# A change to a kernel

A Trainium2 kernel in raw Bass. Each change is traced through the code before it is run; then its result is given, and at the end why.

## The kernel

This version passes the check below. Parts that the changes do not touch are left out, as marked.

~~~python
from contextlib import ExitStack
import concourse.bass as bass
from concourse import mybir
F32 = mybir.dt.float32
F16 = mybir.dt.float16
BF16 = mybir.dt.bfloat16
ALU = mybir.AluOpType
ACT = mybir.ActivationFunctionType
AX_X = mybir.AxisListType.X
P = 128
D = 256
DC = D // P
TOK = 2048
NT = TOK // P
SEQ = 1024
# ... lines 16 to 19 left out
GTOK = GT * P
BANK = 512
HPG = 4
# ... lines 23 to 28 left out
HD0, HEADS0, NEAR = 16, 16, 8
BLOCKS = P // NEAR
MIXES = NT // 2
CHUNK = 8
class Att:
    def __init__(self, heads, kv_heads, causal):
        self.heads, self.kv, self.causal = heads, kv_heads, causal
        self.hd = D // heads
        self.row = 64 if self.hd == 16 else 32
        self.step = self.row if causal else 2 * self.row
        self.qkw = HPG * self.row
        self.tiles = self.qkw // P
        self.groups = heads // HPG
        self.iters = BATCH * self.groups
        self.vh = HPG if kv_heads == heads else 1
        self.scale = float(self.hd) ** -0.5
        self.kvw = kv_heads * self.hd
        self.cols = D + 2 * self.kvw
# ... lines 47 to 53 stand in the diff
        assert self.uses % 2 == 0
    def at(self, g, t):
        if self.causal:
            return g * (GT * 1024) + t * 1024
        return g * (GT * 1024) + (t // 2 * 2048 + t % 2 * self.row)
    def v_at(self, g, t):
        if self.causal:
            return g * (GT * self.kvw) + t * self.kvw
# ... lines 62 to 67 stand in the diff
    def diagonal(self, s):
        h, k = self.sets[s]
# ... lines 70 to 76 stand in the diff
def before(j, n, ring):
    if j >= ring:
        return ring
    last = max(k for k in range(n) if k % ring == j % ring)
    return j + n - last
class Phase:
    def __init__(self, kind, layer, at):
        self.kind, self.layer, self.at = kind, layer, at
        self.att = ATTS[layer]
        self.nb = HID[layer] // P
        n, a = {}, self.att
        if kind in ("ffn", "qkv"):
            n.update(stats_done=GROUPS, var_ready=GROUPS, eps_done=GROUPS, rstd_ready=GROUPS, xn_ready=GROUPS,
                     xt_ready=DC * GROUPS, xh_ready=DC * GROUPS, xl_ready=DC * GROUPS)
        if kind == "ffn":
# ... lines 92 to 94 left out
            n["u_done" if layer == 0 else "bias_added"] = self.nb * GROUPS if layer == 0 else GROUPS
        if kind == "qkv":
            n.update(qkv_ready=NT, hi_ready=NT, qkv_free=NT, dup_done=NT)
            if a.vh == 1:
# ... lines 99 to 105 stand in the diff
            n.update(y_ready=GROUPS, resid=GROUPS)
# ... lines 107 to 113 stand in the diff
        self.n = n
        self.after = {**at, **{k: at.get(k, 0) + v for k, v in n.items()}}
    def __getitem__(self, name):
        return self.at.get(name, 0)
CREDIT = {"down_done": 8, "t_ready": 8, "qkv_free": 2, "pv_done": 2, "p_ready": 4}
def plan():
    phases, at = [], dict(CREDIT)
    for kind, layer in [("ffn", 0), ("qkv", 0), ("mix", 0), ("out", 0), ("ffn", 0),
                        ("ffn", 1), ("qkv", 1), ("att", 1), ("proj", 1), ("ffn", 1)]:
        phases.append(Phase(kind, layer, at))
        at = phases[-1].after
    return phases
def macaron_kernel(nc, x, apart, fc0, down0, fc1, down1, b1, b2, qkv0, wo0, qkv1, wo1, out):
    phases = plan()
    with ExitStack() as ctx:
        def sb(name, cols, dt):
            return ctx.enter_context(nc.sbuf_tensor(name, [P, cols], dt))
        def ps(name, cols):
            return ctx.enter_context(nc.psum_tensor(name, [P, cols], F32))
        def sem(name):
            return ctx.enter_context(nc.semaphore(name))
        def view(t, at, *dims):
            return bass.AP(t, at, [[t.shape[1], P], *[list(d) for d in dims]])
        def view16(t, at, *dims):
            full = t[:, :].bitcast(F16)
            return bass.AP(full.tensor, at, [[t.shape[1] * 2, P], *[list(d) for d in dims]])
        X = sb("X", NT * D, F32)
        QA = sb("QA", NT * 1024, F16)
        KA = sb("KA", NT * 1024, F16)
        VS = sb("VS", NT * D + P // 4, F32)
# ... lines 144 to 150 stand in the diff
        ON = sb("ON", ST_ * HPG * 16, F32)
        RD = sb("RD", ST_ * HPG, F32)
        NM = sb("NM", ST_ * HPG, F32)
        work = sb("work", 5120, F32)
        PR = [work[:, k * HPG * BANK:(k + 1) * HPG * BANK] for k in range(2)]
        XN = work[:, 0:GT * D]
        XH = work[:, 1024:1536].bitcast(F16)
        XL = work[:, 1536:2048].bitcast(F16)
        T = [work[:, 2048 + k * BANK:2048 + (k + 1) * BANK] for k in range(2)]
        U = [work[:, 3072 + k * BANK:3072 + (k + 1) * BANK] for k in range(2)]
        UH = [work[:, 4096 + k * 256:4096 + (k + 1) * 256].bitcast(F16) for k in range(2)]
        UL = [work[:, 4608 + k * 256:4608 + (k + 1) * 256].bitcast(F16) for k in range(2)]
# ... lines 163 to 170 left out
        identb = sb("identb", P, BF16)
        maskb = sb("maskb", P, BF16)
# ... lines 173 to 185 left out
        MT = [sb(f"MT{k}", P, BF16) for k in range(2)]
        two = sb("two", HD0, F16)
        A = ps("A", 2 * BANK)
        B = ps("B", 2 * BANK)
        C = ps("C", 4 * BANK)
        slots = [A, B]
# ... lines 192 to 199 stand in the diff
            quant.append((w, QA[:, :].bitcast(F32)[:, off:off + n], dst))
            off += n
        off, split = 0, []
        for w, dst in ((qkv0, wqkv[0]), (wo0, wo[0]), (qkv1, wqkv[1]), (wo1, wo[1])):
            n = DC * w.shape[1]
            split.append((w, KA[:, :].bitcast(F32)[:, off:off + n], dst))
# ... lines 206 to 208 left out
        def _(sp):
            def tiles(dram, g):
# ... lines 211 to 217 left out
            for g in range(GROUPS):
                sp.dma_start(view(X, g * GT * D, (D, GT), (1, D)), tiles(x, g)).then_inc(x_in, 16)
            for g in range(GROUPS):
                sp.wait_ge(s["resid"], phases[-1]["resid"] + g + 1)
                sp.dma_start(tiles(out, g), view(X, g * GT * D, (D, GT), (1, D))).then_inc(out_done, 16)
            sp.wait_ge(out_done, 16 * GROUPS)
        @block.tensor
        def _(pe):
            def transposes(k, g):
                pe.wait_ge(s["xn_ready"], k["xn_ready"] + g + 1)
                for c in range(DC):
                    for t in range(GT):
                        mm = pe.transpose(A[:, c * BANK + t * P:c * BANK + (t + 1) * P],
                                          XN[:, t * D + c * P:t * D + (c + 1) * P], ident[:, :])
                    mm.then_inc(s["xt_ready"], 1)
            def ffn(k):
                W, V, nb, hid = up[k.layer], down[k.layer], k.nb, HID[k.layer]
                def hidden(g, j):
                    pe.wait_ge(s["t_ready"], k["t_ready"] + g * nb + j - before(j, nb, 4) + 1)
                    for c in range(DC):
                        if j == 0:
                            pe.wait_ge(s["xl_ready"], k["xl_ready"] + g * DC + c + 1)
                        for n, part in enumerate((XH, XL)):
                            mm = pe.matmul(C[:, j % 4 * BANK:(j % 4 + 1) * BANK],
# ... lines 242 to 244 left out
                    mm.then_inc(s["h_ready"], 1)
                def to_model(g, j):
# ... lines 247 to 249 left out
                    for t in range(GT):
                        for n, part in enumerate((UH[j % 2], UL[j % 2])):
                            mm = pe.matmul(B[:, t * D:(t + 1) * D], part[:, t * P:(t + 1) * P],
# ... lines 253 to 255 left out
                    mm.then_inc(s["down_done"], 1)
# ... lines 257 to 268 left out
            def qkv(k):
                a = k.att
                Wh, Wl = wqkv[k.layer]
                def group(g, last):
                    for t in range(GT):
# ... lines 274 to 276 left out
                        for lo in range(0, a.cols, BANK):
                            w, o = min(BANK, a.cols - lo), t % 2 * 2 * BANK + lo
                            for c in range(DC):
                                for n, (p, q) in enumerate(((XH, Wh), (XH, Wl), (XL, Wh))):
                                    mm = pe.matmul(C[:, o:o + w], p[:, c * GTOK + t * P:c * GTOK + (t + 1) * P],
                                                   q[:, c * a.cols + lo:c * a.cols + lo + w],
                                                   start=(c == 0 and n == 0), stop=(c == DC - 1 and n == 2))
                        mm.then_inc(s["qkv_ready"], 1)
# ... lines 285 to 290 left out
            def att(k):
                a = k.att
                nset, nmax = len(a.sets), len(a.maxes)
                def slot(n, i):
                    return slots[(n if i is None else a.lead + n) % 2]
                def slots_free(i):
                    pe.wait_ge(s["copied"], k["copied"] + i * 3 + 3)
                    pe.wait_ge(s["on_ready"], k["on_ready"] + i)
                def turn(src, i, dst):
                    b = i // a.groups
                    at = b * (ST_ * 1024) + (i % a.groups) * a.qkw
                    at = at if isinstance(at, int) else pe.snap(at)
                    for p in range(a.tiles):
                        for t in range(ST_):
# ... lines 305 to 332 stand in the diff
                def score(i, par, x, h):
                    st = x * HPG + h
                    pe.wait_ge(s["p_ready"], k["p_ready"] + i * (HPG * nset) + st - before(st, HPG * nset, 3) + 1)
# ... lines 336 to 349 stand in the diff
                    lo = a.first(x)
                    if x == 0:
                        pe.wait_ge(s["v_ready"], k["v_ready"] + i + 1)
                    if kt == 0:
                        pe.wait_ge(s["o_out"], k["o_out"] + i * 2 + qh)
                    pe.wait_ge(s["p_ready"], k["p_ready"] + i * (HPG * nset) + HPG * (x + 1))
                    for h in range(HPG):
                        v = (kt * a.vh + h % a.vh) * 32
                        mm = pe.matmul(C[32 * h:32 * h + 32, 3 * BANK + lo:4 * BANK], VG[par][:, v:v + 32],
                                       PR[x % 2][:, h * BANK + lo:(h + 1) * BANK],
                                       start=(kt == 0), stop=a.half_ends(x), skip_group_check=True,
                                       tile_position=(0, 32 * h))
                    mm.then_inc(s["pv_done"], 1)
                def half(i, par, more):
                    slots_free(i)
                    m = 0
# ... lines 366 to 372 stand in the diff
                            while more and m < goal:
                                maximum(i + 1, 1 - par, m, slot(2 + m, i))
                                m += 1
# ... lines 376 to 378 left out
                    if more:
                        pe.wait_ge(s["m_written"], k["m_written"] + i + 2)
                    pe.wait_ge(s["o_out"], k["o_out"] + i * 2 + 2)
                    dst = slot(a.uses - 2 if more else 0, i)
                    for t in range(ST_):
                        mm = pe.transpose(dst[:, t * P:(t + 1) * P], OT[:, t * P:(t + 1) * P], ident[:, :])
                    mm.then_inc(s["slot_full"], 1)
# ... lines 386 to 393 left out
                pe.wait_ge(s["m_written"], k["m_written"] + 1)
# ... lines 395 to 401 left out
            def mix(k):
                def turn(seen, src, w, step):
                    at = w * (step * HEADS0)
                    for h in range(HEADS0):
# ... lines 406 to 418 stand in the diff
                    for u in range(2):
                        for r in range(BLOCKS):
                            mm = pe.matmul(A[:, u * BANK + r * HD0:u * BANK + (r + 1) * HD0],
                                           QT1[32 * u:32 * u + 32, r * P:(r + 1) * P], two[32 * u:32 * u + 32, :],
                                           start=(r == 0), stop=True, skip_group_check=True)
# ... lines 424 to 438 stand in the diff
                    pe.wait_ge(s["maxed"], k["maxed"] + w * 4 + 4)
                    pe.transpose(B[0:2 * BLOCKS, 0:P], NM[:, :], ident[:, :]).then_inc(s["b_full"], 1)
                def score(w, par, c):
                    if c == 0:
                        pe.wait_ge(s["m_ready"], k["m_ready"] + w + 1)
                    pe.wait_ge(s["p_ready"], k["p_ready"] + w * 4 + c)
# ... lines 445 to 456 stand in the diff
                    if c == 0:
                        pe.wait_ge(s["v_ready"], k["v_ready"] + w + 1)
                    if c % 2 == 0:
                        pe.wait_ge(s["o_out"], k["o_out"] + w * 2 + c // 2)
                    pe.wait_ge(s["p_ready"], k["p_ready"] + w * 4 + c + 1)
                    for n in range(CHUNK):
                        q, o = n % 4, 2 * BANK + (c % 2 * 2 + n // 4) * P
                        v = (c * CHUNK + n) * 32
                        mm = pe.matmul(C[32 * q:32 * q + 32, o:o + P], VG[par][:, v:v + 32],
                                       PR[c % 2][:, n * P:(n + 1) * P], start=(c % 2 == 0 and n < 4), stop=True,
                                       skip_group_check=True, tile_position=(0, 32 * q))
                    mm.then_inc(s["pv_done"], 1)
                def turn_sums(w, u):
                    pe.wait_ge(s["o_out"], k["o_out"] + w * 2 + u + 1)
                    pe.wait_ge(s["ol_ready"], k["ol_ready"] + w * 2 + u)
                    for n in range(4):
                        mm = pe.transpose(C[:, 3 * BANK + n * P:3 * BANK + (n + 1) * P],
                                          OT[:, u * BANK + n * P:u * BANK + (n + 1) * P], ident[:, :])
                    mm.then_inc(s["ot_full"], 1)
                def turn_out(w, u):
                    pe.wait_ge(s["on_ready"], k["on_ready"] + w * 2 + u + 1)
                    for c in range(DC):
                        mm = pe.transpose(C[:, 3 * BANK + c * P:3 * BANK + (c + 1) * P],
                                          ON[:, u * D + c * P:u * D + (c + 1) * P], ident[:, :])
                    mm.then_inc(s["on_turned"], 1)
# ... lines 482 to 525 left out
            def outward(k):
# ... lines 527 to 529 left out
                with pe.Fori(0, GROUPS) as g:
                    pe.wait_ge(s["resid"], k["resid"] + g)
                    for t in range(GT):
                        for c in range(DC):
                            for n, (p, q) in enumerate(((AH, Wh), (AH, Wl), (AL, Wh))):
                                mm = pe.matmul(B[:, t * D:(t + 1) * D], view(p, g * GTOK + (c * TOK + t * P), (1, P)),
                                               q[:, c * D:(c + 1) * D], start=(c == 0 and n == 0 and t % 2 == 0),
                                               stop=(c == DC - 1 and n == 2), skip_group_check=True)
                    mm.then_inc(s["y_ready"], 1)
            def proj(k):
                Wh, Wl = wo[k.layer]
                pe.wait_ge(s["ao_ready"], k["ao_ready"])
                with pe.Fori(0, GROUPS) as g:
                    for part, src in enumerate((AH, AL)):
                        for c in range(DC):
                            for t in range(GT):
                                o = part * 2 * BANK + c * GTOK + t * P
                                mm = pe.transpose(A[:, :].bitcast(F16)[:, o:o + P],
                                                  view(src, g * (GT * D) + (t * D + c * P), (1, P)), ident16[:, :])
                        mm.then_inc(s["at_ready"], 1)
# ... lines 550 to 552 left out
                    for t in range(GT):
                        for c in range(DC):
                            for n, (p, q) in enumerate(((XH, Wh), (XH, Wl), (XL, Wh))):
                                mm = pe.matmul(B[:, t * D:(t + 1) * D], p[:, c * GTOK + t * P:c * GTOK + (t + 1) * P],
                                               q[:, c * D:(c + 1) * D], start=(c == 0 and n == 0 and t % 2 == 0),
                                               stop=(c == DC - 1 and n == 2), skip_group_check=True)
                    mm.then_inc(s["y_ready"], 1)
            pe.wait_ge(const_ready, 8)
            pe.wait_ge(sums_ready, 1)
            pe.matmul(C[:, 0:4], ones[:, :], sums[:, :], start=True, stop=True).then_inc(tot_ready, 1)
            pe.wait_ge(w_ready, 1)
# ... lines 564 to 566 left out
        def _(act):
# ... lines 568 to 572 left out
            def ffn(k):
                def group(g, last):
                    for j in range(k.nb):
# ... lines 576 to 578 left out
                        src = C[:, j % 4 * BANK:(j % 4 + 1) * BANK]
                        if k.layer == 0:
                            nc.scalar.activation(T[j % 2], src, ACT.Relu, scale=RSCALE).then_inc(s["t_ready"], 1)
                        else:
                            nc.scalar.activation(T[j % 2], src, ACT.Gelu, bias=b1s[:, j:j + 1]).then_inc(s["t_ready"], 1)
# ... lines 584 to 593 left out
            def qkv(k):
                a = k.att
                def group(g, last):
                    for t in range(GT):
                        act.wait_ge(s["qkv_ready"], k["qkv_ready"] + g * GT + t + 1)
                        o = t % 2 * 2 * BANK
                        at, row = a.at(g, t), a.step * (HPG // a.vh)
# ... lines 601 to 604 left out
                        if k.layer == 0:
                            dst = view16(VS, a.v_at(g, t), (4 * a.hd, a.kv), (1, a.hd))
                        else:
                            dst = view(VS, a.v_at(g, t), (a.hd, a.kv), (1, a.hd))
                        nc.scalar.activation(dst, view(C, o + D + a.kvw, (a.hd, a.kv), (1, a.hd)), ACT.Copy,
                                             scale=1 / WSCALE).then_inc(s["hi_ready"], 1)
                    if not last:
                        split_high(k, g + 1)
                split_high(k, 0)
                act.wait_ge(pad_ready, 2 + k.layer)
                with act.Fori(0, GROUPS - 1) as g:
                    group(g, False)
                group(GROUPS - 1, True)
            def att(k):
                a = k.att
                nset = len(a.sets)
# ... lines 621 to 628 stand in the diff
                    act.wait_ge(s["pv_done"], k["pv_done"] + i * nset + x + 1)
                    if qh == 0:
                        act.wait_ge(s["slot_full"], k["slot_full"] + a.lead + i * a.uses)
                    nc.scalar.activation(OT[:, qh * BANK:(qh + 1) * BANK], C[:, 3 * BANK:4 * BANK],
                                         ACT.Copy).then_inc(s["o_out"], 1)
# ... lines 634 to 640 stand in the diff
                        for h in range(HPG):
                            st = x * HPG + h
                            b = st % 3
                            act.wait_ge(s["st_ready"], k["st_ready"] + i * (HPG * nset) + st + 1)
                            nc.scalar.activation(PR[x % 2][:, h * BANK + lo:(h + 1) * BANK],
                                                 C[:, b * BANK + lo:(b + 1) * BANK], ACT.Exp,
                                                 scale=a.scale).then_inc(s["p_ready"], 1)
                        if x and a.half_ends(x - 1):
                            drain(i, x - 1)
                    drain(i, nset - 1)
                    if more:
# ... lines 652 to 658 stand in the diff
                    half(i, 0, True)
                    half(i + 1, 1, True)
                half(a.iters - 2, 0, True)
                half(a.iters - 1, 1, False)
# ... lines 663 to 671 stand in the diff
                    nc.scalar.activation(PR[c % 2][:, 0:CHUNK * P], C[:, 0:CHUNK * P], ACT.Exp,
                                         scale=k.att.scale).then_inc(s["p_ready"], 1)
                def sums_out(w, u):
                    act.wait_ge(s["pv_done"], k["pv_done"] + w * 4 + 2 * u + 2)
                    act.wait_ge(s["ot_full"], k["ot_full"] + w * 2 + u - 1 + 1)
                    nc.scalar.activation(OT[:, u * BANK:(u + 1) * BANK], C[:, 2 * BANK:3 * BANK],
                                         ACT.Copy).then_inc(s["o_out"], 1)
                def high(w, u):
                    act.wait_ge(s["on_turned"], k["on_turned"] + w * 2 + u + 1)
                    t = w * 2 + u
                    at = (t // ST_) * SEQ + (t % ST_) * NEAR
                    for c in range(DC):
                        op = nc.scalar.activation(view(AH, at + c * TOK, (SEQ // HEADS0, HEADS0), (1, NEAR)),
                                                  view(C, 3 * BANK + c * P, (NEAR, HEADS0), (1, NEAR)), ACT.Copy)
                    op.then_inc(s["oh_ready"], 1)
# ... lines 687 to 696 stand in the diff
                    high(w, 0)
# ... lines 698 to 705 stand in the diff
                    half(w + 1, 1, True)
                half(MIXES - 2, 0, True)
                half(MIXES - 1, 1, False)
            def outward(k):
                pass
            def proj(k):
                with act.Fori(0, GROUPS) as g:
                    act.wait_ge(s["at_ready"], k["at_ready"] + g * 2 + 1)
                    nc.scalar.activation(XH, A[:, 0:BANK].bitcast(F16), ACT.Copy).then_inc(s["ah_copied"], 1)
            act.sem_inc(s["t_ready"], CREDIT["t_ready"])
            act.sem_inc(s["p_ready"], CREDIT["p_ready"])
            act.wait_ge(w_in, 16 * 11)
            for n, (_, src, dst) in enumerate(split):
                nc.scalar.activation(dst[0][:, :], src, ACT.Copy, scale=WSCALE).then_inc(high_done, 1)
# ... lines 720 to 722 left out
        def _(dve):
            def statistics(k, g):
# ... lines 725 to 728 left out
                dve.sem_inc(gate, 1)
# ... lines 730 to 810 left out
            def att(k):
                a = k.att
                nmax = len(a.maxes)
                def place(i, of_batch, of_group):
                    b = i // a.groups
                    at = b * of_batch + (i % a.groups) * of_group
                    return at if isinstance(at, int) else dve.snap(at)
# ... lines 818 to 824 stand in the diff
                def maxima(i, n0, full):
                    dve.wait_ge(s["m_written"], k["m_written"] + i)
                    for m in range(nmax):
                        maximum(i, m, full + m, slots[(n0 + m) % 2])
                    at = place(i, ST_ * 1024, a.qkw)
                    dve.wait_ge(s["maxed"], k["maxed"] + (i + 1) * nmax)
                    nm = view(NM, 0, (HPG, ST_), (1, HPG))
                    mh = view(QA, at + 3 * a.hd, (1024, ST_), (a.row, HPG))
                    nc.vector.tensor_copy(mh, nm).then_inc(s["mh_done"], 1)
                    dve.wait_ge(s["mh_done"], k["mh_done"] + i + 1)
                    nc.vector.tensor_tensor(view(QA, at + (3 * a.hd + 1), (1024, ST_), (a.row, HPG)), nm, mh,
                                            ALU.subtract).then_inc(s["m_written"], 1)
                def divide(i, n):
                    u = a.lead + n
                    dve.wait_ge(s["slot_full"], k["slot_full"] + i * a.uses + u + 1)
                    dve.wait_ge(s["ao_ready"], k["ao_ready"] + i)
                    src = slots[u % 2]
                    nc.vector.reciprocal(view(RD, 0, (HPG, ST_), (1, HPG)),
                                         view(src, a.hd, (P, ST_), (32, HPG))).then_inc(s["rd_done"], 1)
# ... lines 844 to 848 left out
                def half(i, more):
                    if more:
                        maxima(i + 1, a.lead + 2, k["slot_full"] + i * a.uses + a.lead + 3)
                    divide(i, a.uses - 2 if more else 0)
# ... lines 853 to 856 left out
                    half(i + 1, True)
                half(a.iters - 2, True)
                half(a.iters - 1, False)
# ... lines 860 to 867 stand in the diff
                    nc.vector.tensor_copy(view(VG[par], 0, (32 * BLOCKS, 2), (32, BLOCKS), (1, HD0)),
                                          view(A, 0, (BANK, 2), (HD0, BLOCKS), (1, HD0))).then_inc(s["v_ready"], 1)
                def maximum(w, c):
                    dve.wait_ge(s["b_full"], k["b_full"] + w * 5 + c + 1)
                    nc.vector.tensor_reduce(NM[:, c * CHUNK:(c + 1) * CHUNK], view(B, 0, (P, CHUNK), (1, P)), AX_X,
                                            ALU.max, negate=True).then_inc(s["maxed"], 1)
                def turned_m(w, par):
                    dve.wait_ge(s["b_full"], k["b_full"] + w * 5 + 5)
                    nc.vector.tensor_copy(MT[par][0:2 * BLOCKS, :], B[0:2 * BLOCKS, 0:P]).then_inc(s["m_ready"], 1)
# ... lines 877 to 912 left out
                dve.wait_ge(v_pad, 4)
# ... lines 914 to 928 left out
            def proj(k):
                with dve.Fori(0, GROUPS) as g:
                    dve.wait_ge(s["at_ready"], k["at_ready"] + g * 2 + 2)
                    nc.vector.tensor_copy(XL, A[:, BANK:2 * BANK].bitcast(F16)).then_inc(s["al_copied"], 1)
# ... lines 933 to 935 left out
            def step(op):
                steps[0] += 1
                op.then_inc(setup_step, 1)
                dve.wait_ge(setup_step, steps[0])
            dve.sem_inc(s["qkv_free"], CREDIT["qkv_free"])
# ... lines 941 to 958 left out
            for n, (_, src, dst) in enumerate(split):
                dve.wait_ge(high_done, n + 1)
                nc.vector.scalar_tensor_tensor(out=dst[1][:, :], in0=src, scalar=WSCALE, in1=dst[0][:, :],
                                               op0=ALU.mult, op1=ALU.subtract)
            nc.vector.tensor_scalar(b2h[:, :], b2h[:, :], 0.5, None, ALU.mult).then_inc(w_ready, 1)
# ... lines 964 to 967 left out
        def _(pool):
# ... lines 969 to 986 left out
            def qkv(k):
                a = k.att
                row = a.step * (HPG // a.vh)
# ... lines 990 to 1009 left out
            def att(k):
# ... lines 1011 to 1016 left out
                def group_v(i, par):
                    if not (isinstance(i, int) and i == 0):
                        pool.wait_ge(s["pv_done"], k["pv_done"] + (i - 1) * nset)
# ... lines 1020 to 1027 stand in the diff
                    w = HPG * a.hd
                    nc.gpsimd.tensor_copy(view(AH, at, (D, ST_), (1, w)), view(ON, 0, (w, ST_), (1, w)))\
                        .then_inc(s["ah_done"], 1)
# ... lines 1031 to 1039 stand in the diff
                    half(i + 1, 1, True)
                half(a.iters - 2, 0, True)
                half(a.iters - 1, 1, False)
            def mix(k):
# ... lines 1044 to 1046 left out
            def ones_of_v(layer):
                a = ATTS[layer]
                for n in range(2):
                    nc.gpsimd.memset(VG[n][:, :], 0.0).then_inc(v_pad, 1)
                pool.wait_ge(v_pad, 4 * layer + 2)
                for n in range(2):
                    nc.gpsimd.memset(view(VG[n], a.hd, (32, ST_ * a.vh)), 1.0).then_inc(v_pad, 1)
                pool.wait_ge(v_pad, 4 * layer + 4)
            def pads(layer):
                a = ATTS[layer]
                if layer == 1:
# ... lines 1058 to 1063 stand in the diff
                        .then_inc(pad_ready, 1)
                else:
                    for n, t in enumerate((QA, KA)):
                        op = nc.gpsimd.tensor_copy(view(t, 3 * a.hd, (a.row, NT * a.heads), (1, NEAR)),
                                                   view(aparts, n * NEAR, (0, NT * a.heads), (1, NEAR)))
                    op.then_inc(pad_ready, 1)
            def proj(k):
                pass
            pool.sem_inc(s["down_done"], CREDIT["down_done"])
            pool.sem_inc(s["pv_done"], CREDIT["pv_done"])
            for n, t in enumerate((ident, ident16, identb, maskb, maskt)):
# ... lines 1075 to 1093 left out
            pool.wait_ge(w_ready, 1)
            nc.gpsimd.memset(VS[:, NT * D:], 0.0).then_inc(pad_ready, 1)
# ... lines 1096 to 1124 left out
~~~

## The check

Each version is built for the chip and then run in the instruction-level simulator with its race detector on. The run must end, and the outputs must be finite and agree with the reference within bounds. A version can fail by a data race, a semaphore race, a deadlock, NaN or inf, wrong values, a read of memory that it has not written, or a refusal by the build. The simulator fills memory that was never written with NaN and refuses most reads of bytes that still belong to an earlier tile.

## Change 1, to the kernel above

~~~diff
--- before.py
+++ after.py
@@ -47,7 +47,7 @@
         self.sets = [(h, k) for h in range(2) for k in range(GT * (h + 1) if causal else ST_)]
         self.maxes = []
         for qt in range(ST_):
-            n = 2 if self.keys(qt) <= BANK else 1
+            n = min(HPG, 2 * BANK // self.width(qt))
             self.maxes += [(qt, list(range(h, h + n))) for h in range(0, HPG, n)]
         self.lead = 2 + len(self.maxes) + 1
         self.uses = self.lead + 1
@@ -62,6 +62,9 @@
         return g * (GT * 2 * D) + (t // 2 * 4 * D + t % 2 * 2 * self.hd)
     def keys(self, qt):
         return P * (qt + 1) if self.causal else SEQ
+    def width(self, qt):
+        w = self.keys(qt)
+        return w if BANK % w == 0 else -(-w // BANK) * BANK
     def first(self, s):
         h, k = self.sets[s]
         return max(0, (k - GT * h) * P) if self.causal else 0
@@ -70,7 +73,7 @@
         return self.causal and k >= GT * h
     def quota(self, s):
         n, last = len(self.maxes), len(self.sets) - 1
-        return min(n, -(-n * s // last))
+        return max(0, min(n, -(-n * (s - 1) // (last - 2))))
     def half_ends(self, s):
         return s + 1 == len(self.sets) or self.sets[s + 1][0] != self.sets[s][0]
 ATTS = (Att(HEADS0, HEADS0, False), Att(32, 8, True))
@@ -99,7 +102,7 @@
                 n["k_dup"] = NT
         if kind == "mix":
             w = MIXES
-            n.update(a_full=4 * w, q_turned=w, k_turned=w, v_turned=w, v_ready=w, b_full=5 * w, maxed=4 * w,
+            n.update(a_full=4 * w, q_turned=w, k_turned=w, k_turned_2=w, v_turned=w, v_ready=w, b_full=5 * w, maxed=4 * w,
                      m_ready=w, st_ready=4 * w, p_ready=4 * w, pv_done=4 * w, o_out=2 * w, ot_full=2 * w,
                      rd_done=2 * w, on_ready=2 * w, on_turned=2 * w, oh_ready=2 * w, ol_ready=2 * w)
         if kind == "out":
@@ -107,7 +110,7 @@
         if kind == "att":
             i, s = a.iters, len(a.sets)
             n.update(slot_full=a.lead + (i - 1) * a.uses + 1, maxed=len(a.maxes) * i, copied=3 * i,
-                     mh_done=i, m_written=i, st_ready=HPG * s * i, p_ready=HPG * s * i, pv_done=s * i,
+                     kz_ready=i, mh_done=i, m_written=i, st_ready=HPG * s * i, p_ready=HPG * s * i, pv_done=s * i,
                      o_out=2 * i, v_ready=i, rd_done=i, on_ready=i, ah_done=i, ao_ready=i)
         if kind == "proj":
             n.update(at_ready=2 * GROUPS, ah_copied=GROUPS, al_copied=GROUPS, y_ready=GROUPS, resid=GROUPS)
@@ -144,7 +147,8 @@
         VG = [sb(f"VG{k}", ST_ * HPG * 32, F32) for k in range(2)]
         QT1 = sb("QT1", 2 * SEQ, F16)
         QT2 = [sb(f"QT2{k}", 2 * SEQ, F16) for k in range(2)]
-        KT = [sb(f"KT{k}", 2 * SEQ, F16) for k in range(2)]
+        K1 = sb("K1", SEQ, F16)
+        KT = [sb(f"KT{k}", HPG * SEQ, F16) for k in range(2)]
         AH = sb("AH", NT * D, F16)
         AL = sb("AL", NT * D, F16)
         OT = sb("OT", 2 * BANK, F32)
@@ -192,8 +196,8 @@
         s = {k: sem(k) for k in sorted({k for ph in phases for k in ph.n})}
         gate, x_in, w_in, const_ready, const_step, sums_ready, tot_ready = (sem(k) for k in (
             "gate", "x_in", "w_in", "const_ready", "const_step", "sums_ready", "tot_ready"))
-        setup_step, high_done, w_ready, pad_zeroed, pad_ready, v_pad, out_done = (sem(k) for k in (
-            "setup_step", "high_done", "w_ready", "pad_zeroed", "pad_ready", "v_pad", "out_done"))
+        setup_step, high_done, w_ready, pad_zeroed, pad_ready, v_pad, k_zeroed, out_done = (sem(k) for k in (
+            "setup_step", "high_done", "w_ready", "pad_zeroed", "pad_ready", "v_pad", "k_zeroed", "out_done"))
         off, quant = 0, []
         for w, dst in ((fc0, up[0]), (down0, down[0]), (fc1, up[1]), (down1, down[1])):
             n = w.shape[0] // P * w.shape[1]
@@ -305,28 +309,23 @@
                             mm = pe.transpose(dst[:, :].bitcast(F16)[:, p * SEQ + t * P:p * SEQ + (t + 1) * P],
                                               view(src, at + (t * 1024 + p * P), (1, P)), ident16[:, :])
                     mm.then_inc(s["slot_full"], 1)
-                def rows(h):
-                    r = h * a.row % P
-                    return slice(r, r + a.row), h * a.row // P * SEQ
                 def maximum(i, par, m, dst):
                     qt, heads = a.maxes[m]
                     if m == 0:
-                        pe.wait_ge(s["copied"], k["copied"] + i * 3 + 2)
+                        pe.wait_ge(s["kz_ready"], k["kz_ready"] + i + 1)
                     elif m > 1:
                         pe.wait_ge(s["maxed"], k["maxed"] + i * nmax + m - 1)
-                    width, begun = a.keys(qt), []
-                    if a.causal:
-                        for w in range(len(heads)):
-                            o = w * BANK + width - P
-                            pe.matmul(dst[:, o:o + P], identb[:, :], maskb[:, :], start=o // BANK not in begun,
-                                      stop=False, skip_group_check=True)
-                            begun.append(o // BANK)
+                    keys, begun = a.keys(qt), []
+                    for w in range(len(heads)):
+                        o = w * a.width(qt) + keys - P
+                        pe.matmul(dst[:, o:o + P], identb[:, :], maskb[:, :], start=o // BANK not in begun,
+                                  stop=False, skip_group_check=True)
+                        begun.append(o // BANK)
                     for w, h in enumerate(heads):
-                        r, tile = rows(h)
-                        for lo in range(0, width, BANK):
-                            o, c = w * BANK + lo, min(BANK, width - lo)
-                            mm = pe.matmul(dst[:, o:o + c], QT1[r, tile + qt * P:tile + (qt + 1) * P],
-                                           KT[par][r, tile + lo:tile + lo + c], start=o // BANK not in begun,
+                        for lo in range(0, keys, BANK):
+                            o, c = w * a.width(qt) + lo, min(BANK, keys - lo)
+                            mm = pe.matmul(dst[:, o:o + c], QT1[:, qt * P:(qt + 1) * P],
+                                           KT[par][:, h * SEQ + lo:h * SEQ + lo + c], start=o // BANK not in begun,
                                            stop=True, skip_group_check=True)
                             begun.append(o // BANK)
                     mm.then_inc(s["slot_full"], 1)
@@ -336,14 +335,13 @@
                     if st == 0:
                         pe.wait_ge(s["copied"], k["copied"] + i * 3 + 3)
                     qh, kt = a.sets[x]
-                    r, tile = rows(h)
                     lo, b = a.first(x), st % 3
                     diagonal = a.diagonal(x)
                     if diagonal:
                         pe.matmul(C[:, b * BANK + lo:b * BANK + lo + P], identb[:, :], maskt[:, :],
                                   start=True, stop=False, skip_group_check=True)
-                    pe.matmul(C[:, b * BANK + lo:(b + 1) * BANK], KT[par][r, tile + kt * P:tile + (kt + 1) * P],
-                              QT2[par][r, tile + qh * BANK + lo:tile + (qh + 1) * BANK],
+                    pe.matmul(C[:, b * BANK + lo:(b + 1) * BANK], KT[par][:, h * SEQ + kt * P:h * SEQ + (kt + 1) * P],
+                              QT2[par][:, qh * BANK + lo:(qh + 1) * BANK],
                               start=not diagonal, stop=True, skip_group_check=True).then_inc(s["st_ready"], 1)
                 def values(i, par, x):
                     qh, kt = a.sets[x]
@@ -366,7 +364,7 @@
                     for x in range(nset):
                         for h in range(HPG):
                             score(i, par, x, h)
-                            if more and x == 0 and h == 2:
+                            if more and x == 0 and h == 1:
                                 turn(QA, i + 1, slot(0, i))
                                 turn(KA, i + 1, slot(1, i))
                             goal = a.quota(x) if h == HPG - 1 else (m + a.quota(x)) // 2 if h == 1 else m
@@ -406,13 +404,16 @@
                         mm = pe.transpose(A[:, :].bitcast(F16)[:, h * P:(h + 1) * P],
                                           seen(src, at + h * step, (1, P)), ident16[:, :])
                     mm.then_inc(s["a_full"], 1)
+                def k_out(w):
+                    pe.wait_ge(s["k_turned"], k["k_turned"] + w + 1)
+                    pe.wait_ge(s["k_turned_2"], k["k_turned_2"] + w + 1)
                 def turn_q(w):
                     turn(view, QA, w, P)
                 def turn_k(w):
                     pe.wait_ge(s["q_turned"], k["q_turned"] + w + 1)
                     turn(view, KA, w, P)
                 def turn_v(w):
-                    pe.wait_ge(s["k_turned"], k["k_turned"] + w + 1)
+                    k_out(w)
                     turn(view16, VS, w, P // 2)
                 def blocks_v(w):
                     pe.wait_ge(s["v_turned"], k["v_turned"] + w + 1)
@@ -424,15 +425,15 @@
                     mm.then_inc(s["a_full"], 1)
                 def maximum(w, par, c):
                     if c == 0:
-                        pe.wait_ge(s["k_turned"], k["k_turned"] + w + 1)
+                        k_out(w)
                         pe.wait_ge(s["m_ready"], k["m_ready"] + w)
                     else:
                         pe.wait_ge(s["maxed"], k["maxed"] + w * 4 + c)
                     u = c // 2
                     for n in range(CHUNK):
                         r = c % 2 * CHUNK + n
-                        mm = pe.matmul(B[:, n * P:(n + 1) * P], QT2[par][64 * u:64 * u + 64, r * P:(r + 1) * P],
-                                       KT[par][64 * u:64 * u + 64, r * P:(r + 1) * P],
+                        mm = pe.matmul(B[:, n * P:(n + 1) * P], QT2[par][:, r * P:(r + 1) * P],
+                                       KT[par][:, (u * BLOCKS + r) * P:(u * BLOCKS + r + 1) * P],
                                        start=(n % 4 == 0), stop=True, skip_group_check=True)
                     mm.then_inc(s["b_full"], 1)
                 def turn_m(w):
@@ -445,12 +446,12 @@
                     u = c // 2
                     for n in range(CHUNK):
                         r = u * BLOCKS + c % 2 * CHUNK + n
-                        pe.matmul(C[:, n * P:(n + 1) * P], bass.AP(identb, r, [[P, 2 * BLOCKS], [0, P]]),
-                                  MT[par][0:2 * BLOCKS, :], start=(n % 4 == 0), stop=False, skip_group_check=True)
+                        pe.matmul(C[:, n * P:(n + 1) * P], view(identb, r, (0, P)), MT[par][:, :], start=(n % 4 == 0), stop=False, skip_group_check=True)
                     for n in range(CHUNK):
                         r = c % 2 * CHUNK + n
-                        mm = pe.matmul(C[:, n * P:(n + 1) * P], KT[par][64 * u:64 * u + 64, r * P:(r + 1) * P],
-                                       QT2[par][64 * u:64 * u + 64, r * P:(r + 1) * P],
+                        mm = pe.matmul(C[:, n * P:(n + 1) * P],
+                                       KT[par][:, (u * BLOCKS + r) * P:(u * BLOCKS + r + 1) * P],
+                                       QT2[par][:, r * P:(r + 1) * P],
                                        start=False, stop=True, skip_group_check=True)
                     mm.then_inc(s["st_ready"], 1)
                 def values(w, par, c):
@@ -621,8 +622,7 @@
                 def copy_out(n, i, dst):
                     u = n if i is None else a.lead + n
                     act.wait_ge(s["slot_full"], k["slot_full"] + (0 if i is None else i * a.uses) + u + 1)
-                    w = a.tiles * SEQ
-                    nc.scalar.activation(dst[:, 0:w], slots[u % 2][:, :].bitcast(F16)[:, 0:w],
+                    nc.scalar.activation(dst[:, 0:SEQ], slots[u % 2][:, :].bitcast(F16)[:, 0:SEQ],
                                          ACT.Copy).then_inc(s["copied"], 1)
                 def drain(i, x):
                     qh = a.sets[x][0]
@@ -634,7 +634,7 @@
                 def half(i, par, more):
                     if more:
                         copy_out(0, i, QT1)
-                        copy_out(1, i, KT[1 - par])
+                        copy_out(1, i, K1)
                     for x in range(nset):
                         lo = a.first(x)
                         act.wait_ge(s["pv_done"], k["pv_done"] + i * nset + x - 1)
@@ -652,7 +652,7 @@
                         copy_out(a.uses - 1, i, QT2[1 - par])
                 nc.scalar.preload_act_table(ACT.Exp)
                 copy_out(0, None, QT1)
-                copy_out(1, None, KT[0])
+                copy_out(1, None, K1)
                 copy_out(a.lead - 1, None, QT2[0])
                 with act.Fori(0, a.iters // 2 - 1) as r:
                     i = act.snap(r * 2)
@@ -663,9 +663,16 @@
             def mix(k):
                 def turned(w, use, name, dst, rows):
                     act.wait_ge(s["a_full"], k["a_full"] + w * 4 + use + 1)
-                    nc.scalar.activation(dst[0:rows, :].rearrange("p (r h n) -> p r h n", r=BLOCKS, h=HEADS0),
-                                         A[0:rows, :].bitcast(F16).rearrange("p (h n r) -> p r h n", r=BLOCKS, h=HEADS0),
+                    nc.scalar.activation(dst.rearrange("p (r h n) -> p r h n", r=BLOCKS, h=HEADS0),
+                                         A[rows, :].bitcast(F16).rearrange("p (h n r) -> p r h n", r=BLOCKS, h=HEADS0),
                                          ACT.Copy).then_inc(s[name], 1)
+                def turned_q(w, par):
+                    turned(w, 0, "q_turned", QT2[par][:, :], slice(0, P))
+                def turned_k(w, par):
+                    act.wait_ge(s["k_turned"], k["k_turned"] + w + 1)
+                    turned(w, 1, "k_turned_2", KT[par][64:P, BLOCKS * P:], slice(64, P))
+                def turned_v(w):
+                    turned(w, 2, "v_turned", QT1[0:64, :], slice(0, 64))
                 def exps(w, c):
                     act.wait_ge(s["pv_done"], k["pv_done"] + w * 4 + c - 1)
                     act.wait_ge(s["st_ready"], k["st_ready"] + w * 4 + c + 1)
@@ -687,10 +694,11 @@
                 def half(w, par, more):
                     exps(w, 0)
                     if more:
-                        turned(w + 1, 0, "q_turned", QT2[1 - par], P)
+                        turned_q(w + 1, 1 - par)
+                        turned_k(w + 1, 1 - par)
                     exps(w, 1)
                     if more:
-                        turned(w + 1, 2, "v_turned", QT1, 64)
+                        turned_v(w + 1)
                     sums_out(w, 0)
                     exps(w, 2)
                     exps(w, 3)
@@ -698,8 +706,9 @@
                     sums_out(w, 1)
                     high(w, 1)
                 nc.scalar.preload_act_table(ACT.Exp)
-                turned(0, 0, "q_turned", QT2[0], P)
-                turned(0, 2, "v_turned", QT1, 64)
+                turned_q(0, 0)
+                turned_k(0, 0)
+                turned_v(0)
                 with act.Fori(0, MIXES // 2 - 1) as r:
                     w = act.snap(r * 2)
                     half(w, 0, True)
@@ -818,7 +827,7 @@
                 def maximum(i, m, full, dst):
                     qt, heads = a.maxes[m]
                     dve.wait_ge(s["slot_full"], full)
-                    src = view(dst, 0, (BANK if len(heads) > 1 else SEQ, len(heads)), (1, a.keys(qt)))
+                    src = view(dst, 0, (a.width(qt), len(heads)), (1, a.keys(qt)))
                     c = qt * HPG + heads[0]
                     nc.vector.tensor_reduce(NM[:, c:c + len(heads)], src, AX_X, ALU.max,
                                             negate=True).then_inc(s["maxed"], 1)
@@ -860,8 +869,8 @@
             def mix(k):
                 def turned_k(w, par):
                     dve.wait_ge(s["a_full"], k["a_full"] + w * 4 + 2)
-                    nc.vector.tensor_copy(KT[par][:, :].rearrange("p (r h n) -> p r h n", r=BLOCKS, h=HEADS0),
-                                          A[:, :].bitcast(F16).rearrange("p (h n r) -> p r h n", r=BLOCKS, h=HEADS0))\
+                    nc.vector.tensor_copy(KT[par][0:64, 0:BLOCKS * P].rearrange("p (r h n) -> p r h n", r=BLOCKS, h=HEADS0),
+                                          A[0:64, :].bitcast(F16).rearrange("p (h n r) -> p r h n", r=BLOCKS, h=HEADS0))\
                         .then_inc(s["k_turned"], 1)
                 def blocks_v(w, par):
                     dve.wait_ge(s["a_full"], k["a_full"] + w * 4 + 4)
@@ -1020,8 +1029,17 @@
                     at = place(i, ST_ * a.kvw, a.vh * a.hd)
                     nc.gpsimd.tensor_copy(view(VG[par], 0, (a.vh * 32, ST_), (32, a.vh), (1, a.hd)),
                                           view(VS, at, (a.kvw, ST_), (a.hd, a.vh), (1, a.hd))).then_inc(s["v_ready"], 1)
+                def spread_k(i, par):
+                    pool.wait_ge(s["copied"], k["copied"] + i * 3 + 2)
+                    pool.sem_inc(gate, 1)
+                    for h in range(HPG):
+                        r = slice(h * a.row, (h + 1) * a.row)
+                        op = nc.gpsimd.tensor_copy(KT[par][r, h * SEQ:(h + 1) * SEQ], K1[r, :])
+                    op.then_inc(s["kz_ready"], 1)
+                    pool.wait_ge(s["kz_ready"], k["kz_ready"] + i + 1)
                 def half(i, par, more):
                     if more:
+                        spread_k(i + 1, 1 - par)
                         group_v(i + 1, 1 - par)
                     pool.wait_ge(s["on_ready"], k["on_ready"] + i + 1)
                     at = place(i, ST_ * D, HPG * a.hd)
@@ -1031,9 +1049,12 @@
                     pool.wait_ge(s["ah_done"], k["ah_done"] + i + 1)
                     nc.gpsimd.tensor_tensor(view(AL, at, (D, ST_), (1, w)), view(ON, 0, (w, ST_), (1, w)),
                                             view(AH, at, (D, ST_), (1, w)), ALU.subtract).then_inc(s["ao_ready"], 1)
+                    pool.wait_ge(s["ao_ready"], k["ao_ready"] + i + 1)
                 pool.wait_ge(s["hi_ready"], k["hi_ready"])
+                spread_k(0, 0)
                 ones_of_v(1)
                 group_v(0, 0)
+                pool.wait_ge(s["v_ready"], k["v_ready"] + 1)
                 with pool.Fori(0, a.iters // 2 - 1) as r:
                     i = pool.snap(r * 2)
                     half(i, 0, True)
@@ -1058,6 +1079,12 @@
                     pool.wait_ge(s["ol_ready"], phases[3]["ol_ready"])
                 nc.gpsimd.memset(QA[:, :].bitcast(F32), 0.0).then_inc(pad_zeroed, 1)
                 nc.gpsimd.memset(KA[:, :].bitcast(F32), 0.0).then_inc(pad_zeroed, 1)
+                for t in KT:
+                    nc.gpsimd.memset(t[:, :].bitcast(F32), 0.0).then_inc(k_zeroed, 1)
+                if layer == 0:
+                    for t in MT:
+                        nc.gpsimd.memset(t[:, :], 0.0).then_inc(k_zeroed, 1)
+                pool.wait_ge(k_zeroed, 4 if layer == 0 else 6)
                 pool.wait_ge(pad_zeroed, 2 * layer + 2)
                 if layer == 1:
                     nc.gpsimd.memset(view(KA, 3 * a.hd, (a.row, NT * 1024 // a.row), (1, 2)), 1.0)\
~~~

### Trace

1. Inventory, in diff order.
- `maxes` packs up to four heads per use; new `width`; `quota` shifted.
- New counts `k_turned_2`, `kz_ready`; new semaphore `k_zeroed`.
- New `K1` (SEQ F16); `KT` grows from 2*SEQ to HPG*SEQ.
- Attention `maximum` and `score` contract over 128 rows; `turn` moves from h == 2 to h == 1.
- Mix: K is split between the halves of `KT`, `k_out` waits on two semaphores, and `MT` is read over 128 rows.
- ACT: `copy_out` fills `K1`; `turned_k` is new.
- DVE: the stride in `maximum` changes; `turned_k` covers rows 0 to 63.
- Pool: `spread_k`, three waits, and memsets of `KT` and `MT`.

2. Slot arithmetic, layer 1 (hd 8, row 32, tiles 1). Keys run 128, 256, 384, 512, 640 to 1024. Widths are 128, 256, 512, 512, then 1024, so n is 4, 4, 2, 2, 1, 1, 1, 1. That gives 1+1+2+2+16 = 22 maxima, lead 25, uses 26. Layer 0 has 32, 35, 36. Both `uses` are even, so the assert holds. The first lead uses end in slot 24 % 2 = 0, and `slot(0, 0)` is 25 % 2 = 1. The alternation continues.

3. Does the quota issue all 22 maxima? There are 12 sets, so last = 11 and the divisor is 9. s=0 gives max(0, -2) = 0, s=1 gives 0, s=2 gives 3, s=10 gives 22 and s=11 gives 22. The first is issued at x=2, h=1, where (0+3)//2 = 1. The turns at x=0, h=1 precede it. All 22 are done after x=10.

4. Can packed masks erase each other? For width 128 the masks go to o = 0, 128, 256, 384, all in bank 0, and only the first has start=True. The Trainium skill's PSUM page says a write without the flag overwrites where the bit is clear and adds where it is set. The other masks therefore overwrite, and the scores then add. For width 256 the masks are at 128, 384, 640, 896; the score at 0:256 overwrites 0:128 and adds on 128:256. For keys 640 the mask is at 512, the score at 0:512 starts bank 0, and the score at 512:640 adds. No matmul crosses a bank. DVE reads at step `a.width(qt)` with count `a.keys(qt)`, the same places, into NM columns c to c+len-1.

5. Contraction over 128 rows. `spread_k` copies rows 32h to 32h+31 into columns h*1024 to h*1024+1023. Everything else in `KT` must be zero. `pads(1)` memsets both `KT`, brings `k_zeroed` to 6 and waits for it before `spread_k` on the same engine. The other Q rows are finite, so their products are zero. `QT1[:, qt*P...]` and `QT2` lie inside the SEQ columns written by `copy_out`.

6. Might the layer 1 memset hit `KT` while mix still reads it? The context line waits `ol_ready` at phases[3], the end of mix. The final low part follows the final PE score through exp, values, sums and transposes. The reads are finished.

7. RAW on `K1` and `KT`. `spread_k(i)` waits `copied` >= 3i+2. ACT makes 3 copies in the prologue, then Q, K, Q2 per half, so 3i+2 is exactly the K copy of i. `maximum` m == 0 waits `kz_ready` >= i+1. The increment sits on the fourth copy only; each Q7 core takes instructions in order, and completion needs all eight cores, so the first three copies are included. Scores of i follow on PE, which has already passed that wait.

8. WAR on `K1`: could ACT overwrite it for i+1 while Pool reads for i? The ACT copy waits `slot_full` of `turn(KA, i+1)`. PE issues that after `maximum(i, 0)`, which waited for `kz_ready` of i. It is ordered. WAR on `KT[1 - par]`: its last readers are PE scores of i-1, issued before `turn(KA, i+1)`; matmuls complete in program order, and then `copied` releases Pool. Slots A and B at m=0 and m=1 are likewise free, since `kz_ready` implies both ACT copies.

9. Deadlock in attention. In half i ACT first needs both turns, which PE issues after st = 0 and 1. Their waits name p_ready from the previous iteration: before(0,48,3) = 3 gives -2, and st=1 gives -1. Pool then spreads, PE reaches x=2 and waits `kz_ready`, and Pool needs nothing later. Pool's `on_ready` wait comes after `spread_k`, and DVE runs maxima(i+1) before divide(i). The chain moves. Prologue: `spread_k(0, 0)` needs two ACT copies; the PE prologue lines are left out, and the sequence of turns before maxima is implied by the slot numbers.

10. Mix layout. `KT` is 4096 columns. u=0, r=15 ends at 2048, and u=1, r=15 ends at 4096. DVE writes [0:64, 0:2048], ACT writes [64:128, 2048:4096], each 16*16*8 = 2048 columns. The opposite quarters stay zero from `pads(0)`. Both `k_turned` and `k_turned_2` are waited in `k_out`, before `maximum` c == 0 and before `turn_v` overwrites A.

11. Bank conflict on A in mix: ACT waits `k_turned` before reading rows 64 to 127, so DVE has finished. It would also be different quadrants. `a_full` use 1 gives w*4+2 on both engines. Closed.

12. Does the earlier ACT wait in mix close a cycle? ACT now needs `turned_k(w+1)` before `exps(w, 1)`, while the old order needed it only before `v_turned`, after `exps(w, 1)`. A cycle exists only if PE issues `turn_k(w+1)` behind a wait for p_ready of c=1, such as `score(w, 2)`, or DVE sits behind similar work. Those orders (PE 482 to 525, DVE 877 to 912) are left out. The printed lines show no cycle.

13. `MT` rows 32 to 127: zeroed by Pool, `k_zeroed` 4, before `pad_ready` reaches 2, for which ACT waits in qkv 0. DVE's `turned_m` comes far later, through QT2 and PE. The identity column picked by `view(identb, r, (0, P))` has a one at row r < 32 only, so the sum keeps its value.

14. Operands: Pool touches only SBUF. Slices start at partitions 0, 32, 64, 96 or 64. `gate` gets another increment, but no printed wait reads it. Three more semaphores are added.

15. Space: growth is 2 KiB for `K1` and 8 KiB for `KT`. The printed buffers up to `work` sum to about 176.4 KiB. Weight widths and several constants are left out, so the total cannot be formed; room is possibly tight against about 208 KiB.

16. Weighing. No certain fault is found. The riskiest new access is Pool's spread into `KT[1 - par]`, closed by `copied` >= 3i+2 ahead and `kz_ready` behind. Residual risks are the unseen mix order (deadlock) and the space total (refusal). The forecast is a pass.

Verdict before the run: it passes the check (chance of passing: 77 in 100).

### Result

The version passed the check.

## Why change 1 passed

A near version failed with a data race:

~~~text
RaceCondition: Serialization hazard (Pool instruction with Q7 core 0 writing SBUF partitions 32-47 then Pool instruction with Q7 core 2 writing SBUF partitions 32-47): the earlier instruction is Pool instruction #167 and engine Pool is only synchronized with Pool instructions through #165 when the current instruction issues; two Q7 cores both reading, or both writing, the same 16 SBUF partitions at the same time can corrupt data and hang the Pool engine (seen on trn2 hardware). Make the Pool engine wait for the earlier instruction's completion before it issues the current one.
Earlier instruction:
[cut]
~~~

From that version to this one:

~~~diff
--- before.py
+++ after.py
@@ -1032,8 +1032,10 @@
                 def spread_k(i, par):
                     pool.wait_ge(s["copied"], k["copied"] + i * 3 + 2)
+                    pool.sem_inc(gate, 1)
                     for h in range(HPG):
                         r = slice(h * a.row, (h + 1) * a.row)
                         op = nc.gpsimd.tensor_copy(KT[par][r, h * SEQ:(h + 1) * SEQ], K1[r, :])
                     op.then_inc(s["kz_ready"], 1)
+                    pool.wait_ge(s["kz_ready"], k["kz_ready"] + i + 1)
                 def half(i, par, more):
                     if more:
@@ -1048,8 +1050,10 @@
                     nc.gpsimd.tensor_tensor(view(AL, at, (D, ST_), (1, w)), view(ON, 0, (w, ST_), (1, w)),
                                             view(AH, at, (D, ST_), (1, w)), ALU.subtract).then_inc(s["ao_ready"], 1)
+                    pool.wait_ge(s["ao_ready"], k["ao_ready"] + i + 1)
                 pool.wait_ge(s["hi_ready"], k["hi_ready"])
                 spread_k(0, 0)
                 ones_of_v(1)
                 group_v(0, 0)
+                pool.wait_ge(s["v_ready"], k["v_ready"] + 1)
                 with pool.Fori(0, a.iters // 2 - 1) as r:
                     i = pool.snap(r * 2)
~~~

The easiest place to break is the new `spread_k` on Pool. Its copies use `r = slice(h * a.row, (h + 1) * a.row)`, so with row 32 they start at 0, 32, 64 and 96. Q7 cores are counted from the operand's start partition, so for h = 1, core 0 writes 32-47, as in the message. A full-height Pool instruction gives those partitions to core 2. The GPSIMD page adds that consecutive Pool instructions are no barrier between cores.

In the near version `spread_k(0, 0)` ran straight into the full-height `nc.gpsimd.memset(VG[n][:, :], 0.0)` of `ones_of_v(1)`. The message fits that direction, core 0 then core 2. The likely pair is #167, the h = 1 copy, and that memset; the message does not name it.

`pool.wait_ge(s["kz_ready"], k["kz_ready"] + i + 1)` closes this side. The four copies use cores 0 and 1 on disjoint rows, so they need no wait between them. The opposite direction, full-height work before each spread after `spread_k(0, 0)`, is closed by the waits on `ao_ready` after the AL subtraction and on `v_ready` after `group_v(0, 0)`. Removing either of those alone is not run.

On a chip. No chip run of this version is shown, and a pass in the simulator leaves that open.

The trace in hindsight. The forecast was right, but the deciding hazard was not traced. Step 7 justified the `kz_ready` increment for PE, step 14 listed starts "0, 32, 64, 96", and step 16 named `kz_ready` behind the spread. None asked which Q7 core serves those rows in the neighbouring full-height Pool instructions, or why the `ao_ready` and `v_ready` waits stand there.

Recounted: 22 maxima, quotas 0, 0, 3, 22, waits -2 and -1, 4096 columns, 176.4 KiB.

Steps 9, 12 and 15 rested partly on left-out lines. The pass settles, for this version in the simulator, the mix-order deadlock doubt and the space doubt.

To carry over. When a change adds Pool copies on partition slices with a nonzero start, map the Q7 cores from each operand's start and check for a completion wait between them and full-height Pool instructions, both before and after.
